# A change to a kernel

A Trainium2 kernel in Tile. Each change is traced through the code before it is run; then its result is given, and at the end why.

## The inputs

From the reference program:

~~~python
kernel_name = 'mk_gnn_ffn_d1_gnn_r8_42f988'
_drawn_inputs = setup_inputs
def setup_inputs(seed: int=0):
    np.random.seed(seed)
    _w = jnp.asarray
    def _rec_inputs():
        import jax
        import jax.numpy as jnp
        _gk = jax.random.key(seed)
        x = -0.0006008 + 1.001 * jax.random.normal(jax.random.fold_in(_gk, 1), (6250, 256), jnp.float32)
        src = jax.random.randint(jax.random.fold_in(_gk, 2), (100000,), 0, 6250, jnp.int32)
        dst = jax.random.randint(jax.random.fold_in(_gk, 3), (100000,), 0, 6250, jnp.int32)
        _o = jnp.argsort(dst, stable=True)
        src = src[_o]
        dst = dst[_o]
        return (x, src, dst)
    x, src, dst = _rec_inputs()
    def _L0_gnn_setup():
        import jax, jax.numpy as jnp
        import numpy as np
        N_NODES = 1250
        key = jax.random.key(seed)
        k1, k2, k3, k4 = jax.random.split(key, 4)
        h = jax.random.normal(k1, (N_NODES, 256), dtype=jnp.float32)
        edge_index = jax.random.randint(k2, (2, 40000), 0, N_NODES, dtype=jnp.int64)
        W = jax.random.normal(k3, (256, 512), dtype=jnp.float32) * (1.0 / np.sqrt(512.0))
        b = jax.random.normal(k4, (256,), dtype=jnp.float32) * 0.01
        return {'h': h, 'edge_index': edge_index, 'W': W, 'b': b}
    _L0_gnn_all = _L0_gnn_setup()
    _L0_gnn_in = {k: v for k, v in _L0_gnn_all.items() if k in ('W', 'b')}
    del _L0_gnn_all
    def _L0_ffn_setup():
        import jax, jax.numpy as jnp
        import numpy as np
        E = 8
        K = 2
        D = 256
        H = 512
        DOUT = 256
        EPS = 1e-05
        key = jax.random.key(seed)
        ks = jax.random.split(key, 9)
        s = 0.02
        return {'x': jax.random.normal(ks[0], (4, 1024, D), jnp.float32), 'gamma': 1.0 + 0.05 * jax.random.normal(ks[1], (D,), jnp.float32), 'beta': 0.05 * jax.random.normal(ks[2], (D,), jnp.float32), 'Wr': 0.01 * jax.random.normal(ks[3], (D, E), jnp.float32), 'br': jnp.zeros((E,), jnp.float32), 'W1': s * jax.random.normal(ks[4], (E, D, H), jnp.float32), 'b1': s * jax.random.normal(ks[5], (E, H), jnp.float32), 'W2': s * jax.random.normal(ks[6], (E, H, DOUT), jnp.float32), 'b2': s * jax.random.normal(ks[7], (E, DOUT), jnp.float32)}
    _L0_ffn_all = _L0_ffn_setup()
    _L0_ffn_in = {k: v for k, v in _L0_ffn_all.items() if k in ('gamma', 'beta', 'Wr', 'br', 'W1', 'b1', 'W2', 'b2')}
    del _L0_ffn_all
    return {'x': x, 'src': src, 'dst': dst, 'L0_gnn_W': _L0_gnn_in['W'], 'L0_gnn_b': _L0_gnn_in['b'], 'L0_ffn_gamma': _L0_ffn_in['gamma'], 'L0_ffn_beta': _L0_ffn_in['beta'], 'L0_ffn_Wr': _L0_ffn_in['Wr'], 'L0_ffn_br': _L0_ffn_in['br'], 'L0_ffn_W1': _L0_ffn_in['W1'], 'L0_ffn_b1': _L0_ffn_in['b1'], 'L0_ffn_W2': _L0_ffn_in['W2'], 'L0_ffn_b2': _L0_ffn_in['b2']}
def setup_inputs(seed=0):
    import zlib
    import numpy as np
    out = dict(_drawn_inputs(seed))
    spreads = {'L0_ffn_br': (0.0, 0.1)}
    factors = {'L0_gnn_b': 7.441,
     'L0_ffn_gamma': 7.443,
     'L0_ffn_beta': 6.444,
     'L0_ffn_b1': 8.0,
     'L0_ffn_b2': 5.237}
    for name, (base, spread) in spreads.items():
        noise = np.random.default_rng([zlib.crc32(name.encode()), seed]).standard_normal(out[name].shape)
        drawn = base * np.exp(spread * noise) if base else spread * noise
        out[name] = jnp.asarray(drawn.astype(out[name].dtype))
    for name, factor in factors.items():
        out[name] = (out[name] * factor).astype(out[name].dtype)
    return out
~~~

## The kernel

This version passes the check below. Parts that the changes do not touch are left out, as marked.

~~~python
from contextlib import ExitStack
import concourse.bass as bass
import concourse.tile as tile
from concourse import mybir
from concourse.masks import make_identity
from concourse._compat import with_exitstack
F32 = mybir.dt.float32
I32 = mybir.dt.int32
AF = mybir.ActivationFunctionType
ALU = mybir.AluOpType
AX = mybir.AxisListType
PSUM = bass.MemoryType.PSUM
DRAM = bass.MemoryType.DRAM
ET = mybir.EngineType
P = 128
EPS = 1e-5
C = 14
TB = 4
UB = 2
TG = 4
CW = 8
CAP = 64
XT = 3
GB = 3
XG = 16
@with_exitstack
def gnn_ffn_kernel(ctx: ExitStack, tc: tile.TileContext, x, x_cols, src, dst, gw_t, gb, gamma, beta,
                   wr, br, w1, b1, w2, b2, out):
    nc = tc.nc
    N, D = x.shape
    E = src.shape[0]
    NX, H = w1.shape[0], w1.shape[2]
    KD, KH = D // P, H // P
    NT = -(-N // P)
    TAIL = N - (NT - 1) * P
    EW = C * P
    W = -(-E // EW)
    WF = E // EW
    ER = E - WF * EW
    DA = D + 1
    HR = NT * P
    sizes = [TG] + [CW] * ((W - 4 * TG) // CW) + [TG] * 3
    assert sum(sizes) == W
    chunks = [(sum(sizes[:i]), n) for i, n in enumerate(sizes)]
    def share(nw):
        return P * nw // TG
    def more_at(nw):
        return NX * share(nw) + CAP
    def slot_number(nw):
        return more_at(nw) + XT * P
    SC = slot_number(CW) + CAP
    const = ctx.enter_context(tc.tile_pool(name="const", bufs=1))
    small = ctx.enter_context(tc.tile_pool(name="small", bufs=3))
    ps = ctx.enter_context(tc.tile_pool(name="ps", bufs=2, space=PSUM))
    dram = ctx.enter_context(tc.tile_pool(name="dram", bufs=1, space=DRAM))
    z_d = dram.tile([HR, D], F32, name="z_d")
    u_d = dram.tile([HR, D], F32, name="u_d")
    sums_d = [dram.tile([P, DA], F32, name=f"sums_d{i}") for i in range(2)]
    y_d = [dram.tile([slot_number(nw), D], F32, name=f"y_d{i}") for i, (_, nw) in enumerate(chunks)]
    AR = -(-(N + EW) // P)
    x1_d = dram.tile([W * P, D], F32, name="x1_d")
    acc_d = dram.tile([AR * P, DA], F32, name="acc_d")
    ident = const.tile([P, P], F32, name="ident")
    make_identity(nc, ident)
    ones = const.tile([P, P], F32, name="ones")
    nc.vector.memset(ones, 1.0)
    before = const.tile([P, NX, NX], F32, name="before")
    cols = ps.tile([P, 2 * P], F32, name="cols", bufs=1)
    lane = const.tile([P, 1], F32, name="lane")
    col = cols[:, :P]
    upper = const.tile([P, P], F32, name="upper")
    fast_pools = ctx.enter_context(ExitStack())
    edges = fast_pools.enter_context(tc.tile_pool(name="edges", bufs=1))
    rstd_x = edges.tile([P, NT], F32, name="rstd_x")
    u_pools = fast_pools.enter_context(ExitStack())
    u_pool = u_pools.enter_context(tc.tile_pool(name="u", bufs=2))
    x_t = u_pool.tile([P, NT, KD, P], F32, name="x_t", bufs=1)
    gc = u_pool.tile([P, 2 * KD, D], F32, name="gc", bufs=1)
    early_pools = ctx.enter_context(ExitStack())
    early = early_pools.enter_context(tc.tile_pool(name="early", bufs=2, side="right"))
    gw_sb = early.tile([P, 2 * KD, D], F32, name="gw_sb", bufs=1)
# ... lines 82 to 86 left out
    ej = early.tile([P, NX, NX], I32, name="ej", bufs=1)
    nc.gpsimd.iota(ej, pattern=[[-1, NX], [1, NX]], base=0, channel_multiplier=0)
    coli = early.tile([P, 2 * P], I32, name="coli", bufs=1)
    nc.gpsimd.iota(coli, pattern=[[1, 2 * P]], base=0, channel_multiplier=0)
    lanei = early.tile([P, 1], I32, name="lanei", bufs=1)
    nc.gpsimd.iota(lanei, pattern=[[1, 1]], base=0, channel_multiplier=1)
    def constants():
        nc.vector.tensor_scalar(before, ej, 0.0, None, op0=ALU.is_lt)
        nc.vector.tensor_copy(cols, coli)
        nc.vector.tensor_copy(lane, lanei)
        nc.vector.tensor_scalar(upper, col, lane, None, op0=ALU.is_gt)
    def root(a, n, width):
        r = small.tile([P, width], F32, name="root")
        nc.scalar.activation(r[:, :n], a[:, :n], AF.Sqrt)
        return r
    def rsqrt(y, a, r, n, width):
        nc.vector.reciprocal(y[:, :n], r[:, :n])
        t = small.tile([P, width], F32, name="newton")
        nc.vector.tensor_mul(t[:, :n], y[:, :n], y[:, :n])
        nc.vector.tensor_mul(t[:, :n], t[:, :n], a[:, :n])
        nc.vector.tensor_scalar(t[:, :n], t[:, :n], -0.5, 1.5, op0=ALU.mult, op1=ALU.add)
        nc.vector.tensor_mul(y[:, :n], y[:, :n], t[:, :n])
    def statistics(mv, t):
        st = small.tile([P, 6], F32, name="st")
        nc.vector.bn_stats(st, t)
        nc.vector.bn_aggr(mv, st)
    class Group:
        pass
    def load_x(pool, name, t0, n, width, bufs):
        full = n - 1 if t0 + n == NT and TAIL < P else n
        xt = pool.tile([P, width, D], F32, name=name, bufs=bufs)
        if full < n:
            nc.vector.memset(xt[:, full, :], 0.0)
            nc.sync.dma_start(xt[:TAIL, full, :], x[(t0 + full) * P:N, :])
        step = 1 if t0 == 0 and width == TB else TB
        for i in range(0, full, step):
            m = min(step, full - i)
            nc.sync.dma_start(xt[:, i:i + m, :],
                              x[(t0 + i) * P:(t0 + i + m) * P, :].rearrange("(t p) d -> p t d", p=P))
        return xt
    def rows_of(d, t0, n):
        return d[t0 * P:(t0 + n) * P, :].rearrange("(t p) d -> p t d", p=P)
    def center_weights(h):
        pc = ps.tile([P, D], F32, name="pm")
        for k in range(KD):
            nc.tensor.matmul(pc, ones, gw_sb[:, h * KD + k, :], start=(k == 0), stop=(k == KD - 1))
        for k in range(KD):
            nc.vector.scalar_tensor_tensor(gc[:, h * KD + k, :], pc, -1.0 / D, gw_sb[:, h * KD + k, :],
                                           op0=ALU.mult, op1=ALU.add)
    def product(t0, n, k0):
        pz = ps.tile([P, 2, D], F32, name="ph")
        for i in range(n):
            for k in range(KD):
                nc.tensor.matmul(pz[:, i, :], x_t[:, t0 + i, k, :], gc[:, k0 + k, :],
                                 start=(k == 0), stop=(k == KD - 1))
        return pz
    def z_statistics(t0, some):
        n = min(TB, NT - t0)
        if 0 in some:
            mvs[t0] = small.tile([P, TB, 2], F32, name="mv")
        for i in some:
            if i < n:
                statistics(mvs[t0][:, i, :], xts[t0][:, i, :])
    def z_deviations(t0):
        n = min(TB, NT - t0)
        a = small.tile([P, TB], F32, name="var_eps")
        nc.vector.tensor_scalar(a[:, :n], mvs[t0][:, :n, 1], EPS, None, op0=ALU.add)
        rsqrt(rstd_x[:, t0:t0 + n], a, root(a, n, TB), n, TB)
    def z_block(t0, between):
        n = min(TB, NT - t0)
        after = t0 + TB
        zt = early.tile([P, TB, D], F32, name="zt", bufs=3)
        for i in range(0, n, 2):
            m = min(2, n - i)
            pz = product(t0 + i, m, KD)
            for j in range(m):
                t = t0 + i + j
                nc.scalar.activation(zt[:, i + j, :], pz[:, j, :], AF.Identity, scale=rstd_x[:, t:t + 1])
            if i + m == n or t0 >= blocks[-3]:
                i0 = i if t0 >= blocks[-3] else 0
                nc.sync.dma_start(rows_of(z_d, t0 + i0, i + m - i0), zt[:, i0:i + m, :])
            if after in blocks:
                z_statistics(after, range(i, i + 2))
            if between:
                between.pop(0)()
        if after in blocks:
            z_deviations(after)
    src_i = const.tile([P, W, C], I32, name="src_i")
    dst_i = const.tile([P, W, C], I32, name="dst_i")
    wrong = const.tile([P, 6], F32, name="wrong")
    def load_edges():
        parts = []
        for idx, name in ((dst, "dst_r"), (src, "src_r")):
            r = early.tile([W, EW], I32, name=name, bufs=1)
            if ER:
                if idx is dst:
                    nc.gpsimd.iota(r, pattern=[[1, EW]], base=N, channel_multiplier=0)
                else:
                    nc.gpsimd.memset(r, 0)
                nc.sync.dma_start(r[WF:, :ER], idx[WF * EW:E].rearrange("(g j) -> g j", g=1))
            nc.sync.dma_start(r[:WF, :], idx[:WF * EW].rearrange("(g j) -> g j", g=WF))
            parts.append(r)
        follow = early.tile([W, 1], I32, name="follow", bufs=1)
        nc.vector.memset(follow, N + EW)
        nc.sync.dma_start(follow[:W - 1, :], bass.AP(tensor=dst.tensor, offset=dst.offset + EW,
                                                       ap=[[EW, W - 1], [1, 1]]))
        return parts, follow
    def place_edges(parts, follow):
        HC = C // 2
        fs = []
        for r, name in zip(parts, ("dst_f", "src_f")):
            f = early.tile([W, EW], F32, name=name, bufs=1)
            nc.gpsimd.tensor_copy(f, r)
            fs.append(f)
        def turn_edges(f, to, c0):
            pt = ps.tile([P, HC, W], F32, name="pm")
            for c in range(HC):
                nc.tensor.transpose(pt[:, c, :], f[:, (c0 + c) * P:(c0 + c + 1) * P], ident[:W, :W])
            nc.vector.tensor_copy(to.rearrange("p g c -> p c g")[:, c0:c0 + HC, :], pt)
        QE = EW // 4
        down = early.tile([W, QE], F32, name="down", bufs=1)
        def compare(i):
            at, n = i * QE, QE if i < 3 else QE - 1
            if i == 0:
                nc.vector.memset(wrong, 0.0)
            nc.vector.tensor_tensor(down[:, :n], fs[0][:, at + 1:at + 1 + n], fs[0][:, at:at + n], op=ALU.is_lt)
            if n < QE:
                nc.vector.tensor_tensor(down[:, n:], follow, fs[0][:, EW - 1:], op=ALU.is_lt)
            nc.vector.reduce_sum(wrong[:W, i:i + 1], down, axis=AX.X)
        return [lambda f=f, to=to, c0=c0: turn_edges(f, to, c0)
                for f, to in ((fs[1], src_i), (fs[0], dst_i)) for c0 in range(0, C, HC)], [lambda i=i: compare(i) for i in range(4)]
    start_i = edges.tile([1, W], I32, name="start_i")
    span_i = edges.tile([1, W], I32, name="span_i")
    bases = edges.tile([P, 2, W + 1], F32, name="bases")
    token = edges.tile([P, W], F32, name="token")
    tail_i = edges.tile([P, 2], I32, name="tail_i")
    wrongs = const.tile([1, 1], F32, name="wrongs")
    def place_windows():
        rows = early.tile([1, 2, W + 1], F32, name="rows", bufs=1)
        nc.vector.tensor_copy(rows[:, 0, :W], base_i)
        nc.vector.memset(rows[:, 0, 0:1], 0.0)
        nc.vector.memset(rows[:, 0, W:], float(N))
        nc.vector.memset(rows[:, 1, W:], 0.0)
        nc.vector.tensor_tensor(rows[:, 1, :W], rows[:, 0, 1:], rows[:, 0, :W], op=ALU.subtract)
        furthest = early.tile([1, W], F32, name="furthest", bufs=1)
        nc.vector.tensor_scalar(furthest, cols[0:1, :W], float(P - 1), float(N - P), op0=ALU.mult, op1=ALU.min)
        nc.vector.tensor_tensor(start_i, rows[:, 0, :W], furthest, op=ALU.min)
        nc.vector.tensor_scalar(span_i, rows[:, 1, :W], 0.0, float(P - 1), op0=ALU.max, op1=ALU.min)
        pb = ps.tile([P, 2, W + 1], F32, name="py", bufs=1)
        nc.tensor.matmul(pb, ones[0:1, :], rows, start=True, stop=True)
        nc.vector.tensor_copy(bases, pb)
    def place_rows():
        nc.vector.tensor_scalar(token, bases[:, 1, :W], lane, None, op0=ALU.is_gt)
        tail_f = early.tile([P, 2], F32, name="tail_f", bufs=1)
        nc.vector.tensor_tensor(tail_f[:, 0:1], bases[:, 0, W - 1:W], lane, op=ALU.add)
        nc.vector.tensor_scalar(tail_f[:, 1:2], tail_f[:, 0:1], float(N - 1), None, op0=ALU.min)
        nc.vector.tensor_copy(tail_i, tail_f)
    def check_windows():
        wide = early.tile([P, W], F32, name="wide", bufs=1)
        nc.vector.tensor_scalar(wide[:, :W - 1], bases[:, 1, :W - 1], float(P - 1), None, op0=ALU.is_gt)
        nc.vector.tensor_scalar(wide[:, W - 1:], bases[:, 1, W - 1:W], float(P), None, op0=ALU.is_gt)
        nc.vector.reduce_sum(wrong[:, 4:5], wide, axis=AX.X)
        nc.vector.tensor_scalar(wrong[:, 5:6], bases[:, 0, W - 2:W - 1], float(N - P), None, op0=ALU.is_gt)
    def sum_wrongs():
        pw = ps.tile([1, 6], F32, name="py", bufs=1)
        nc.tensor.matmul(pw, ones[:, 0:1], wrong, start=True, stop=True)
        nc.vector.reduce_sum(wrongs, pw, axis=AX.X)
    def u_stages():
        def load(B):
            B.x = load_x(u_pool, "xu", B.first, B.n, UB, 4)
        def one(B):
            B.ut = u_pool.tile([P, UB, D], F32, name="u_t", bufs=3)
            nc.vector.tensor_tensor(B.ut[:, :B.n, :], B.x[:, :B.n, :],
                                    gb_sb[:, None, :].to_broadcast([P, B.n, D]), op=ALU.add)
        def two(B):
            pu = product(B.first, B.n, 0)
            for i in range(B.n):
                t = B.first + i
                nc.vector.scalar_tensor_tensor(B.ut[:, i, :], pu[:, i, :], rstd_x[:, t:t + 1], B.ut[:, i, :],
                                               op0=ALU.mult, op1=ALU.add)
        def put(B):
            nc.sync.dma_start(rows_of(u_d, B.first, B.n), B.ut[:, :B.n, :])
        pairs = []
        for t0 in range(0, NT, UB):
            B = Group()
            B.first, B.n = t0, min(UB, NT - t0)
            pairs.append(B)
        for B in pairs[:3]:
            load(B)
        def step(t):
            if t + 3 < len(pairs):
                load(pairs[t + 3])
            if t < len(pairs):
                one(pairs[t])
                two(pairs[t])
            if t > 0:
                put(pairs[t - 1])
        return [lambda t=t: step(t) for t in range(len(pairs) + 1)]
    blocks = list(range(0, NT, TB))
    mvs, xts = {}, {}
    def load_block(t0):
        n = min(TB, NT - t0)
        xts[t0] = load_x(early, "xt", t0, n, TB, 6)
        nc.sync.dma_start(x_t[:, t0:t0 + n], x_cols[:, t0:t0 + n])
    base_i = early.tile([1, W], I32, name="base_i", bufs=1)
    for t0 in blocks[:4]:
        load_block(t0)
    edge_parts = load_edges()
    gb_sb = u_pool.tile([P, D], F32, name="gb_sb", bufs=1)
    nc.sync.dma_start(gb_sb, bass.AP(tensor=gb.tensor, offset=gb.offset, ap=[[0, P], [1, D]]))
    nc.sync.dma_start(base_i, bass.AP(tensor=dst.tensor, offset=dst.offset, ap=[[0, 1], [EW, W]]))
    steps, checks = place_edges(*edge_parts)
    steps = [constants, lambda: center_weights(0)] + steps + [place_windows, place_rows, *checks, check_windows, sum_wrongs]
    center_weights(1)
    z_statistics(0, range(TB))
    z_deviations(0)
    for t0 in blocks:
        if t0 + 4 * TB in blocks:
            load_block(t0 + 4 * TB)
        elif t0 == blocks[-3]:
            u_tasks = u_stages()
        z_block(t0, steps if t0 >= blocks[3] else None)
    assert not steps
    zero = u_pool.tile([CAP, D], F32, name="zero", bufs=1)
    nc.vector.memset(zero, 0.0)
    early_pools.close()
    br_sb = const.tile([P, NX], F32, name="br_sb")
    gamma_sb = const.tile([P, KD], F32, name="gamma_sb")
    beta_sb = const.tile([P, KD], F32, name="beta_sb")
    wr_sb = const.tile([P, KD, NX], F32, name="wr_sb")
    b1_sb = const.tile([P, NX, KH], F32, name="b1_sb")
    b2_sb = const.tile([P, NX, D], F32, name="b2_sb")
    def all_rows(row, dims):
        return bass.AP(tensor=row.tensor, offset=row.offset, ap=[[0, P], *dims])
    loads = [(br_sb, all_rows(br, [[1, NX]])), (gamma_sb, gamma),
             (beta_sb, beta), (wr_sb, wr.rearrange("(k p) e -> p k e", p=P)), (b1_sb, b1),
             (b2_sb, all_rows(b2, [[D, NX], [1, D]]))]
    loads += [(y_d[i][NX * share(nw):more_at(nw), :], zero) for i, (_, nw) in enumerate(chunks)]
    def weights(pool):
        w1_sb = pool.tile([P, NX, KD, H], F32, name="w1_sb", bufs=1)
        w2_sb = pool.tile([P, NX, KH, D], F32, name="w2_sb", bufs=1)
        parts = [(w1_sb[:, e], w1[e].rearrange("(k p) h -> p k h", p=P)) for e in range(NX)]
        parts += [(w2_sb[:, e], w2[e].rearrange("(k p) d -> p k d", p=P)) for e in range(NX)]
        return w1_sb, w2_sb, parts
    xg = [edges.tile([P, DA], F32, name=f"xg{i}") for i in range(XG)]
    for g in xg:
        nc.vector.memset(g[:, D:], 1.0)
    def variances(G):
        n = G.n
        G.a = small.tile([P, TG], F32, name="var_eps4")
        nc.vector.tensor_scalar(G.a[:, :n], G.mv[:, :n, 1], 1.0 + EPS, EPS * EPS, op0=ALU.mult, op1=ALU.add)
    def norms(G, work):
        n = G.n
        y = small.tile([P, TG], F32, name="rstd")
        rsqrt(y, G.a, G.root, n, TG)
        G.xn = []
        for i in range(n):
            xn = work.tile([P, D], F32, name="xn", bufs=min(n, TG))
            nc.vector.tensor_scalar(xn, G.x1[i], G.mv[:, i, 0:1], y[:, i:i + 1],
                                    op0=ALU.subtract, op1=ALU.mult)
            G.xn.append(xn)
        G.xn_t = work.tile([P, KD, TG, P], F32, name="xn_t", bufs=1)
    def roots(G):
        G.root = root(G.a, G.n, TG)
    def turn(G, k):
        pt = ps.tile([P, TG, P], F32, name="pm")
        for i in range(G.n):
            nc.tensor.transpose(pt[:, i, :], G.xn[i][:, k * P:(k + 1) * P], ident)
        nc.scalar.activation(G.xn_t[:, k, :G.n, :], pt[:, :G.n, :], AF.Identity,
                             bias=beta_sb[:, k:k + 1], scale=gamma_sb[:, k:k + 1])
    def route(G, work):
        n = G.n
        pl = ps.tile([P, TG, NX], F32, name="pm")
# ... lines 360 to 363 left out
        lg = small.tile([P, TG, NX], F32, name="lg", bufs=2)
        nc.vector.tensor_tensor(lg[:, :n], pl[:, :n], br_sb[:, None, :].to_broadcast([P, n, NX]),
                                op=ALU.add)
        top = small.tile([P, TG], F32, name="top")
        nc.vector.reduce_max(top[:, :n], lg[:, :n], axis=AX.X)
        less = small.tile([P, TG, NX], F32, name="less", bufs=2)
# ... lines 370 to 374 left out
        ahead = small.tile([P, TG, NX, NX], F32, name="ahead", bufs=1)
# ... lines 376 to 378 left out
        above = small.tile([P, TG, NX, NX], F32, name="above", bufs=1)
        nc.vector.tensor_tensor(above[:, :n], other, own, op=ALU.is_gt)
        nc.vector.tensor_add(above[:, :n], above[:, :n], ahead[:, :n])
        G.rank = work.tile([P, TG, NX], F32, name="rank", bufs=2)
        nc.vector.reduce_sum(G.rank[:, :n], above[:, :n], axis=AX.X)
    def exps(G):
        G.ex = small.tile([P, TG, NX], F32, name="ex", bufs=2)
        nc.scalar.activation(G.ex[:, :G.n], G.less[:, :G.n], AF.Exp)
    def weigh(G, work):
        n = G.n
        nc.vector.scalar_tensor_tensor(G.ex[:, :n], G.rank[:, :n], 2.0, G.ex[:, :n],
                                       op0=ALU.is_lt, op1=ALU.mult)
        total = small.tile([P, TG], F32, name="wsum")
        nc.vector.reduce_sum(total[:, :n], G.ex[:, :n], axis=AX.X)
        nc.vector.reciprocal(total[:, :n], total[:, :n])
        G.w = work.tile([P, TG, NX], F32, name="w", bufs=GB)
        nc.vector.tensor_tensor(G.w[:, :n], G.ex[:, :n], total[:, :n, None].to_broadcast([P, n, NX]),
                                op=ALU.mult)
    work = fast_pools.enter_context(tc.tile_pool(name="work", bufs=2, side="right"))
    HC = C // 2
    xs = work.tile([P, CW * KD * 2 * P + CAP], F32, name="xs", bufs=1)
    for n in {CW, sizes[0]}:
        nc.vector.memset(xs[:, n * KD * 2 * P:n * KD * 2 * P + CAP], 0.0)
    def window_rows(g):
        r = nc.values_load(start_i[0:1, g:g + 1], engines=(ET.SP,), min_val=0, max_val=N - P,
                           skip_runtime_bounds_check_because="clamped to it")
        return bass.ds(r, P)
    def gather(g, c):
        nc.gpsimd.indirect_dma_start(
            out=xg[(g * C + c) % XG][:, :D], out_offset=None, in_=z_d[:, :],
            in_offset=bass.IndirectOffsetOnAxis(ap=src_i[:, g, c:c + 1], axis=0))
    def hot_tiles(V, c):
        if c == 0:
            V.rel = small.tile([P, C], F32, name="rel")
            nc.vector.tensor_scalar(V.rel, dst_i[:, V.g, :], bases[:, 0, V.g:V.g + 1], None, op0=ALU.subtract)
        hot = work.tile([P, HC, P], F32, name="hot")
        V.hot.append(hot)
        nc.vector.tensor_tensor(hot, col[:, None, :].to_broadcast([P, HC, P]),
                                V.rel[:, c:c + HC, None].to_broadcast([P, HC, P]), op=ALU.is_equal)
    def add_edges(V, c):
        if c == 0:
            V.pS = ps.tile([P, DA], F32, name="pS")
        nc.tensor.matmul(V.pS, V.hot[c // HC][:, c % HC, :], xg[(V.g * C + c) % XG],
                         start=(c == 0), stop=(c == C - 1))
    def shared_row(V):
        if V.g > 0:
            nc.vector.tensor_tensor(V.pS[0:1, :], V.pS[0:1, :], V.before.row, op=ALU.add)
    def keep_sums(V):
        V.sums = work.tile([P, DA], F32, name="sums", bufs=1)
        nc.scalar.activation(V.sums, V.pS, AF.Copy)
    def put_sums(V):
        if V.g < W - 1:
            nc.sync.dma_start(sums_d[V.g % 2], V.sums)
    def share_row(V):
        if V.g < W - 1:
            r = nc.values_load(span_i[0:1, V.g:V.g + 1], engines=(ET.SP,), min_val=0, max_val=P - 1,
                               skip_runtime_bounds_check_because="clamped to it")
            V.row = work.tile([1, DA], F32, name="row", bufs=1)
            nc.sync.dma_start(V.row, sums_d[V.g % 2][bass.ds(r, 1), :])
    def load_u(V):
        V.x1 = work.tile([P, D], F32, name="x1", bufs=TG)
        if V.g < W - 1:
            nc.sync.dma_start(V.x1, u_d[window_rows(V.g), :])
        else:
            nc.gpsimd.indirect_dma_start(
                out=V.x1, out_offset=None, in_=u_d[:, :],
                in_offset=bass.IndirectOffsetOnAxis(ap=tail_i[:, 1:2], axis=0))
    def window_x1(V):
        rdeg = small.tile([P, 1], F32, name="rdeg")
        nc.vector.tensor_scalar(rdeg, V.pS[:, D:], 1.0, None, op0=ALU.max)
        nc.vector.reciprocal(rdeg, rdeg)
        nc.vector.scalar_tensor_tensor(V.x1, V.pS[:, :D], rdeg, V.x1, op0=ALU.mult, op1=ALU.add)
        nc.sync.dma_start(x1_d[V.g * P:(V.g + 1) * P, :], V.x1)
    def choices(G):
        n = G.n
        both = G.both = small.tile([P, 2, TG, NX], F32, name="both", bufs=2)
        nc.vector.scalar_tensor_tensor(both[:, 0], G.rank, 2.0,
                                       token[:, G.first:G.first + n, None].to_broadcast([P, n, NX]),
                                       op0=ALU.is_lt, op1=ALU.mult)
        less = small.tile([P, TG, NX, NX], F32, name="ahead", bufs=1)
        nc.vector.tensor_tensor(less, both[:, 0, :, None, :].to_broadcast([P, n, NX, NX]),
                                before[:, None, :, :].to_broadcast([P, n, NX, NX]), op=ALU.mult)
        nc.vector.reduce_sum(both[:, 1], less, axis=AX.X)
    def count_tokens(G, K, j0):
        n, both = G.n, G.both
        pc = ps.tile([P, 3, TG, NX], F32, name="pm")
# ... lines 465 to 467 left out
        place = work.tile([P, TG, NX], F32, name="place", bufs=GB)
        nc.vector.scalar_tensor_tensor(place, pc[:, 2], 1.0, both[:, 0], op0=ALU.add, op1=ALU.mult)
        G.place = place
        q = small.tile([P, TG, NX], F32, name="q", bufs=2)
        nc.vector.tensor_tensor(q, both[:, 0], pc[:, 1], op=ALU.mult)
        nc.vector.tensor_add(q, q, place)
        q2 = G.to = small.tile([P, 2, TG], F32, name="q2", bufs=2)
        for r in range(2):
            mine = small.tile([P, TG, NX], F32, name="mine", bufs=2)
# ... lines 477 to 479 left out
    def one_hot_slots(G, i):
        to = work.tile([P, 2 * P], F32, name="to", bufs=3)
        nc.vector.tensor_scalar(to, cols, G.to[:, 0, i:i + 1], None, op0=ALU.is_equal)
        nc.vector.scalar_tensor_tensor(to, cols, G.to[:, 1, i:i + 1], to, op0=ALU.is_equal, op1=ALU.add)
        G.one_hot[i] = to
    def sort_tokens(G, i, j):
        px = ps.tile([P, KD, 2 * P], F32, name="pm")
        for k in range(KD):
            nc.tensor.matmul(px[:, k, :], G.xn[i][:, k * P:(k + 1) * P], G.one_hot[i], start=True, stop=True)
        for k in range(KD):
            at = (j * KD + k) * 2 * P
            nc.scalar.activation(xs[:, at:at + 2 * P], px[:, k, :], AF.Identity,
                                 bias=beta_sb[:, k:k + 1], scale=gamma_sb[:, k:k + 1])
    def share_runs(K):
        nw = K.nw
        K.count_e = K.count[:, 0, :nw, :].rearrange("o j e -> o e j")
        runs = K.runs_f = small.tile([1, NX, CW, 2], F32, name="runs", bufs=2)
        for e0 in range(0, NX, NX // 2):
            some = slice(e0, e0 + NX // 2)
            part = small.tile([1, NX // 2, CW, CW], F32, name="above", bufs=1)
# ... lines 500 to 503 left out
        over = K.over = small.tile([1, NX, CW], F32, name="over", bufs=1)
        nc.vector.tensor_add(over[:, :, :nw], runs[:, :, :nw, 0], K.count_e)
        nc.vector.tensor_scalar(over[:, :, :nw], over[:, :, :nw], float(share(nw)), None, op0=ALU.is_gt)
        within = small.tile([1, NX, CW], F32, name="within", bufs=1)
        nc.vector.scalar_tensor_tensor(within[:, :, :nw], over[:, :, :nw], 0.0, K.count_e,
                                       op0=ALU.is_equal, op1=ALU.mult)
        K.kept = small.tile([1, NX], F32, name="kept", bufs=1)
        nc.vector.reduce_sum(K.kept, within[:, :, :nw], axis=AX.X)
    def place_runs(K):
        nw, runs = K.nw, K.runs_f
        rest = small.tile([1, NX], F32, name="rest", bufs=1)
        nc.vector.reduce_sum(rest, K.count_e, axis=AX.X)
        nc.vector.tensor_tensor(rest, rest, K.kept, op=ALU.subtract)
        tiles = K.tiles = small.tile([1, 2, NX], F32, name="tiles", bufs=1)
        more = small.tile([1, NX, CW], F32, name="within", bufs=1)
# ... lines 519 to 521 left out
        lower8 = small.tile([1, NX, NX], F32, name="lower8", bufs=1)
# ... lines 523 to 525 left out
        shift = small.tile([1, NX], F32, name="shift", bufs=1)
# ... lines 527 to 529 left out
        at = small.tile([1, NX, CW], F32, name="within", bufs=1)
# ... lines 531 to 537 left out
        K.runs = work.tile([1, NX, CW, 2], I32, name="runs_i")
        nc.vector.tensor_copy(K.runs[:, :, :nw, :], runs[:, :, :nw, :])
    def tile_experts(K):
        tiles = K.tiles
        cmp = small.tile([1, XT, NX], F32, name="cmp", bufs=1)
        end = small.tile([1, NX], F32, name="end", bufs=1)
# ... lines 544 to 546 left out
        of = small.tile([1, XT], F32, name="of", bufs=1)
        nc.vector.reduce_sum(of, cmp, axis=AX.X)
        K.expert = work.tile([1, XT], I32, name="expert_i")
        nc.vector.tensor_scalar(K.expert, of, float(NX - 1), None, op0=ALU.min)
        high = small.tile([1, 3], F32, name="high", bufs=1)
# ... lines 552 to 556 left out
    def find_rows(K):
        nw = K.nw
        pr = ps.tile([P, NX, CW], F32, name="pm")
        nc.tensor.matmul(pr[:, :, :nw], ones[0:1, :], K.runs_f[:, :, :nw, 0], start=True, stop=True)
        for i0, G in zip(range(0, nw, TG), K.groups):
            G.rows = work.tile([P, 2, TG], I32, name="rows_i", bufs=W // TG)
            G.w2 = work.tile([P, 2, TG], F32, name="w2", bufs=W // TG)
            row = small.tile([P, TG, NX], F32, name="q", bufs=2)
# ... lines 565 to 568 left out
            rows_f = small.tile([P, 2, TG], F32, name="rows_f", bufs=2)
            for r in range(2):
                for what, to in ((row, rows_f), (G.w, G.w2)):
                    mine = small.tile([P, TG, NX], F32, name="mine", bufs=2)
# ... lines 573 to 575 left out
    def copy_runs(K, e, j0, nw):
        if e == 0 and j0 == 0:
            assert K.index < 2 or Ks[K.index - 2].left == 0
            if K.index < 2:
                xe.append(slots.tile([P, KD, SC], F32, name=f"xe{K.index}", bufs=1))
# ... lines 581 to 593 left out
    def expert_stages(K):
        S, UE = share(K.nw), 2 * P // share(K.nw)
        def hidden(U, h):
            if h == 0:
                U.hid = slots.tile([P, KH, 2 * P], F32, name="hid")
            ph = ps.tile([P, KH // 2, 2 * P], F32, name="ph")
# ... lines 600 to 612 left out
        def result(U, h):
            if h == 0:
                U.py = ps.tile([P, 2, D], F32, name="py", bufs=1)
            for c in range(KH):
                nc.tensor.matmul(U.py[:, h, :], U.hid[:, c, h * P:(h + 1) * P], w2_sb[:, U.e + h * UE // 2, c, :],
                                 start=(c == 0), stop=(c == KH - 1))
            if h == 1:
                ys = slots.tile([P, 2, D], F32, name="rows", bufs=3)
                nc.vector.tensor_tensor(ys, U.py, b2_sb[:, U.e:U.e + UE, :].to_broadcast([P, 2, D]), op=ALU.add)
                nc.sync.dma_start(y_d[K.index][U.e * S:U.e * S + 2 * P, :].rearrange("(t p) d -> p t d", p=P), ys)
                K.left -= 1
        def one(T):
# ... lines 625 to 630 left out
            ph = ps.tile([P, H], F32, name="ph")
# ... lines 632 to 635 left out
            T.pre = slots.tile([P, H], F32, name="rows", bufs=3)
            nc.vector.tensor_copy(T.pre, ph)
        def two(T):
            pt = ps.tile([P, KH, P], F32, name="ph")
            for c in range(KH):
                nc.tensor.transpose(pt[:, c, :], T.pre[:, c * P:(c + 1) * P], ident)
            T.hid = slots.tile([P, KH, 2 * P], F32, name="hid")
            for c in range(KH):
                nc.scalar.activation(T.hid[:, c, :P], pt[:, c, :], AF.Gelu,
                                     bias=b1_sb[:, bass.ds(T.e, 1), c:c + 1].rearrange("p a c -> p (a c)"))
        def three(T):
            py = ps.tile([P, 2, D], F32, name="py", bufs=1)
            for c in range(KH):
                nc.tensor.matmul(py[:, 0, :], T.hid[:, c, :P],
                                 w2_sb[:, bass.ds(T.e, 1), c, :].rearrange("p a d -> p (a d)"),
                                 start=(c == 0), stop=(c == KH - 1))
            ys = slots.tile([P, 2, D], F32, name="rows", bufs=3)
            nc.vector.tensor_tensor(ys[:, 0, :], py[:, 0, :],
                                    b2_sb[:, bass.ds(T.e, 1), :].rearrange("p a d -> p (a d)"), op=ALU.add)
            at = more_at(K.nw) + T.first * P
            nc.sync.dma_start(y_d[K.index][at:at + P, :], ys[:, 0, :])
            K.left -= 1
        items = []
        for e in range(0, NX, UE):
            U = Group()
            U.e = e
            items.append([[(1.8 if UE == 1 else 2.0, lambda U=U, h=h: hidden(U, h)) for h in range(2)],
                          [(1.75, lambda U=U, h=h: result(U, h)) for h in range(2)]])
        for i in range(XT):
            T = Group()
            T.first = i
            items.append([[(1.7, lambda T=T: one(T))], [(0.5, lambda T=T: two(T))], [(1.75, lambda T=T: three(T))]])
        K.left = len(items)
        return [(us, f, K) for t in range(len(items) + 2) for d in range(3)
                if 0 <= t - d < len(items) and d < len(items[t - d]) for us, f in items[t - d][d]]
    def spare():
        nonlocal spares
        spares += 1
        return xg[(W * C + spares - 1) % XG][:, :D]
    def store(K, j, o):
        g = K.first + j
        if g < W - 1:
            nc.sync.dma_start(out[window_rows(g), :], o)
        else:
            nc.gpsimd.indirect_dma_start(
                out=out[:, :], out_offset=bass.IndirectOffsetOnAxis(ap=tail_i[:, 0:1], axis=0),
                in_=o, in_offset=None, bounds_check=N - 1, oob_is_err=False)
    def gather_rows(K, j, V):
        g = K.first + j
        gathered = now >= W * C - XG
        V.o = spare() if gathered else slots.tile([P, D], F32, name="o", bufs=1)
        nc.sync.dma_start(V.o, x1_d[g * P:(g + 1) * P, :])
        G, i = K.groups[j // TG], j % TG
        V.y2 = [spare() if gathered else slots.tile([P, D], F32, name="y2", bufs=2) for _ in range(2)]
        for r in range(2):
            nc.gpsimd.indirect_dma_start(
                out=V.y2[r], out_offset=None, in_=y_d[K.index][:, :],
                in_offset=bass.IndirectOffsetOnAxis(ap=G.rows[:, r, i:i + 1], axis=0))
    def add_rows(K, j, V):
        G, i = K.groups[j // TG], j % TG
        for r in range(2):
            nc.vector.scalar_tensor_tensor(V.o, V.y2[r], G.w2[:, r, i:i + 1], V.o, op0=ALU.mult, op1=ALU.add)
        store(K, j, V.o)
    hundreds = edges.tile([1, CW], F32, name="hundreds")
    nc.vector.tensor_scalar(hundreds, cols[0:1, :CW], float(P), None, op0=ALU.mult)
    tasks, later, xe, Ks, sums, adds = [], {}, [], [], [], []
    slots, w1_sb, w2_sb = None, None, None
    now, spent, rate, clock, due, spares = None, 0.0, 0.0, 0.0, 0.0, 0
    ends = [(first + n) * C - 1 for first, n in chunks]
    class Steps:
        def __init__(self, index):
            nw, short = chunks[index][1], index >= len(chunks) - 2
            if short:
                self.x1, self.var, self.roots, self.norms, self.turn = 2, 4, 5, 7, 10
                self.route, self.exps, self.weigh, self.choices, self.count = 13, 15, 16, 17, 19
                self.hot, self.sort, self.each, self.tiles, self.copied, self.pace = 22, 25, 1, 22, 28, 1
            else:
                self.x1, self.var, self.roots, self.norms, self.turn = 3, 6, 8, 11, 15
                self.route, self.exps, self.weigh, self.choices, self.count = 20, 22, 24, 25, 29
                self.hot, self.sort, self.each, self.tiles, self.copied, self.pace = 32, 36, 2, 34, 44, 1.5
            self.placed = self.copied + int(NX * nw // TG * self.pace) + 1
    steps_of = [Steps(i) for i in range(len(chunks))]
    def deadline(index):
        if index + 1 == len(chunks):
            return None
        t = ends[index + 1] + steps_of[index + 1].placed
        if chunks[index][1] > chunks[index + 1][1] or index == len(chunks) - 3:
            t = ends[index + 2] + steps_of[index + 2].copied - 4
        return t
    def at(t, f, *args):
        later.setdefault(max(t, now), []).append(lambda: f(*args))
    def window_done(V, G, K, t):
        i, j, S = V.g - G.first, V.g - K.first, steps_of[K.index]
        G.x1.append(V.x1)
        shared_row(V)
        at(t + 1, keep_sums, V)
        at(t + 4, put_sums, V)
        at(t + 8, share_row, V)
        at(t + S.x1, window_x1, V)
        at(t + S.x1, statistics, G.mv[:, i, :], V.x1)
        if i < TG - 1:
            return
        at(t + S.var, variances, G)
        at(t + S.roots, roots, G)
        at(t + S.norms, norms, G, work)
        for k in range(KD):
            at(t + S.turn + k, turn, G, k)
        at(t + S.route, route, G, work)
        at(t + S.exps, exps, G)
        at(t + S.weigh, weigh, G, work)
        at(t + S.choices, choices, G)
        at(t + S.count, count_tokens, G, K, j - i)
        G.one_hot = [None] * TG
        for m in range(TG):
            at(t + S.hot + S.each * m, one_hot_slots, G, m)
            at(t + S.sort + S.each * m, sort_tokens, G, m, j - i + m)
        if j == K.nw - 1:
            at(t + S.tiles, share_runs, K)
            at(t + S.tiles + S.each, place_runs, K)
            at(t + S.tiles + 2 * S.each, tile_experts, K)
            for n in range(NX * K.nw // TG):
                e, j0 = divmod(n * TG, K.nw)
                at(t + S.copied + int(n * S.pace), copy_runs, K, e, j0, TG)
            at(t + S.copied + 1, find_rows, K)
            at(t + S.placed, start_experts, K)
    def start_experts(K):
        nonlocal rate
        tasks.extend(expert_stages(K))
        Ks.append(K)
        rate, total = 0.0, 0.0
        for L in Ks:
            total += sum(us for us, _, of in tasks if of is L)
            if L.left and deadline(L.index):
                rate = max(rate, 1.01 * total / (deadline(L.index) - now))
        if K.index == len(chunks) - 1:
            rate = 2.0
        sums.extend((K, j) for j in range(K.nw))
    def sum_rows():
# ... lines 774 to 777 left out
        while sums and not sums[0][0].left and clock >= due and left < 100:
# ... lines 779 to 781 left out
            V = Group()
# ... lines 783 to 786 left out
            due = clock + 12.0 if left >= XG else max(due, clock - 6.0) + (4.0 if left > 0 else 2.4)
    def after(t):
        nonlocal now, spent, clock
        now = t
# ... lines 791 to 801 left out
    def new_window(g, V_before):
        V = Group()
        V.g, V.before, V.hot = g, V_before, []
        hot_tiles(V, 0)
        return V
    V = new_window(0, None)
# ... lines 808 to 812 left out
    for index, (first, nw) in enumerate(chunks):
        K = Group()
        K.index, K.first, K.nw, K.groups = index, first, nw, []
        K.count = work.tile([1, 2, CW, NX], F32, name="count")
        for g in range(first, first + nw):
            if g % TG == 0:
                G = Group()
                G.n, G.first, G.x1 = TG, g, []
                G.mv = small.tile([P, TG, 2], F32, name="mv4", bufs=2)
                K.groups.append(G)
            if g > 0:
                V = V_next
            for c in range(C):
# ... lines 826 to 836 left out
                if u_tasks and t % 2 == 0:
                    u_tasks.pop(0)()
                    if not u_tasks:
                        u_pools.close()
                        slots = fast_pools.enter_context(tc.tile_pool(name="slots", bufs=2))
# ... lines 842 to 854 left out
    wrong_i = const.tile([1, 1], I32, name="wrong_i")
# ... lines 856 to 859 left out
    with tc.If(wrong_r > 0), tc.tile_pool(name="gp", bufs=1) as gp:
        w1_sb, w2_sb, parts = weights(gp)
        for to, what in parts:
            nc.sync.dma_start(to, what)
        zeros = gp.tile([P, DA], F32, name="zeros")
# ... lines 865 to 867 left out
        lower = gp.tile([P, P], F32, name="lower")
        nc.vector.tensor_scalar(lower, col, lane, None, op0=ALU.is_lt)
        with tc.For_i(0, W * C) as j:
            idx = gp.tile([P, 2], I32, name="idx")
            for k, i in enumerate((src_i, dst_i)):
                nc.vector.tensor_copy(idx[:, k:k + 1], i.rearrange("p a b -> p (a b)")[:, bass.ds(j, 1)])
            ze = gp.tile([P, DA], F32, name="ze")
# ... lines 875 to 878 left out
            own = gp.tile([P, 1], F32, name="own")
            nc.vector.tensor_copy(own, idx[:, 1:2])
            pr = ps.tile([P, P], F32, name="pm")
            nc.tensor.transpose(pr, own.to_broadcast([P, P]), ident)
            same = gp.tile([P, P], F32, name="same")
            nc.vector.tensor_scalar(same, pr, own, None, op0=ALU.is_equal)
            earlier = gp.tile([P, P], F32, name="earlier")
            nc.vector.tensor_mul(earlier, same, lower)
            count = gp.tile([P, 1], F32, name="count")
            nc.vector.reduce_sum(count, earlier, axis=AX.X)
            spare = gp.tile([P, 1], F32, name="spare")
            nc.vector.scalar_tensor_tensor(spare, lane, float(N), own, op0=ALU.add, op1=ALU.subtract)
            nc.vector.scalar_tensor_tensor(spare, count, 0.0, spare, op0=ALU.is_gt, op1=ALU.mult)
            to = gp.tile([P, 1], I32, name="to")
            nc.vector.tensor_add(to, spare, own)
            pm = ps.tile([P, DA], F32, name="pS")
            nc.tensor.matmul(pm, same, ze, start=True, stop=True)
            merged = gp.tile([P, DA], F32, name="merged")
# ... lines 897 to 900 left out
        def node_tile(rows):
            G = Group()
            G.n = 1
            sums = gp.tile([P, DA], F32, name="sums")
            uw = gp.tile([P, D], F32, name="uw")
            nc.sync.dma_start(sums, acc_d[rows, :])
            nc.sync.dma_start(uw, u_d[rows, :])
            rdeg = gp.tile([P, 1], F32, name="rdeg")
            nc.vector.tensor_scalar(rdeg, sums[:, D:], 1.0, None, op0=ALU.max)
            nc.vector.reciprocal(rdeg, rdeg)
            acc = gp.tile([P, D], F32, name="acc")
            nc.vector.scalar_tensor_tensor(acc, sums[:, :D], rdeg, uw, op0=ALU.mult, op1=ALU.add)
            G.x1 = [acc]
            G.mv = gp.tile([P, 1, 2], F32, name="mv1")
# ... lines 915 to 923 left out
            for e in range(NX):
                hid = gp.tile([P, KH, P], F32, name="hid")
                for c in range(KH):
                    ph = ps.tile([P, P], F32, name="ph")
# ... lines 928 to 931 left out
                py = ps.tile([P, D], F32, name="py", bufs=1)
                for c in range(KH):
                    nc.tensor.matmul(py, hid[:, c, :], w2_sb[:, e, c, :], start=(c == 0), stop=(c == KH - 1))
                y = gp.tile([P, D], F32, name="y")
# ... lines 936 to 941 left out
def kernel(**inputs):
# ... lines 943 to 945 left out
    def columns(x):
        rows = np.concatenate([x, np.zeros((-len(x) % P, x.shape[1]), x.dtype)])
        return rows.reshape(-1, P, x.shape[1] // P, P).transpose(3, 0, 2, 1)
# ... lines 949 to 968 left out
    args = [nc.dram_tensor(k, v.shape, mybir.dt.from_np(v.dtype), kind="ExternalInput").ap()
            for k, v in arrays.items()]
    out = nc.dram_tensor("out_dram", a["x"].shape, F32, kind="ExternalOutput").ap()
# ... lines 972 to 976 left out
~~~

## The check

Each version is built for the chip and then run in the instruction-level simulator with its race detector on. The run must end, and the outputs must be finite and agree with the reference within bounds. A version can fail by a data race, a semaphore race, a deadlock, NaN or inf, wrong values, a read of memory that it has not written, or a refusal by the build. The simulator fills memory that was never written with NaN and refuses most reads of bytes that still belong to an earlier tile. Tile gives a tile its slot at its first write; tiles of one tag take their slots in the order in which the code first writes them, while other ready work may be reordered; a deadlock over slots is found when the kernel is built. The race detector takes semaphore waits and drains, with what follows from them, as order. Queue order serves between TensorE's matmuls and transposes, except in the row-tile case below; on another engine it does not order a compute instruction's write after an earlier compute instruction's read, whatever the distance. It also counts as data races, when nothing orders them, two engines on one PSUM bank and 32-partition quadrant, reads included; two matmuls from different row tiles of one tiling mode into one bank and quadrant; and two Pool instructions in which different Q7 cores both read or both write the same 16 partitions, the cores being counted from each operand's start partition. A wait on an engine's compute instruction covers its earlier compute instructions. Most reads of SBUF or PSUM bytes last written under another tensor's name are refused, padding included.

## Change 1, to the kernel above

~~~diff
--- before.py
+++ after.py
@@ -39,7 +39,7 @@
     ER = E - WF * EW
     DA = D + 1
     HR = NT * P
-    sizes = [TG] + [CW] * ((W - 4 * TG) // CW) + [TG] * 3
+    sizes = [CW] * ((W - 2 * TG) // CW) + [TG] * 2
     assert sum(sizes) == W
     chunks = [(sum(sizes[:i]), n) for i, n in enumerate(sizes)]
     def share(nw):
@@ -92,7 +92,7 @@
     nc.gpsimd.iota(lanei, pattern=[[1, 1]], base=0, channel_multiplier=1)
     def constants():
         nc.vector.tensor_scalar(before, ej, 0.0, None, op0=ALU.is_lt)
-        nc.vector.tensor_copy(cols, coli)
+        nc.scalar.activation(cols, coli, AF.Copy)
         nc.vector.tensor_copy(lane, lanei)
         nc.vector.tensor_scalar(upper, col, lane, None, op0=ALU.is_gt)
     def root(a, n, width):
@@ -140,21 +140,18 @@
                 nc.tensor.matmul(pz[:, i, :], x_t[:, t0 + i, k, :], gc[:, k0 + k, :],
                                  start=(k == 0), stop=(k == KD - 1))
         return pz
-    def z_statistics(t0, some):
-        n = min(TB, NT - t0)
-        if 0 in some:
-            mvs[t0] = small.tile([P, TB, 2], F32, name="mv")
+    def z_statistics(S, some):
+        if S.mv is None:
+            S.mv = small.tile([P, 2 * TB, 2], F32, name="mv", bufs=2)
         for i in some:
-            if i < n:
-                statistics(mvs[t0][:, i, :], xts[t0][:, i, :])
-    def z_deviations(t0):
-        n = min(TB, NT - t0)
-        a = small.tile([P, TB], F32, name="var_eps")
-        nc.vector.tensor_scalar(a[:, :n], mvs[t0][:, :n, 1], EPS, None, op0=ALU.add)
-        rsqrt(rstd_x[:, t0:t0 + n], a, root(a, n, TB), n, TB)
+            t = S.first + i
+            statistics(S.mv[:, i, :], xts[t - t % TB][:, t % TB, :])
+    def z_deviations(S):
+        a = small.tile([P, 2 * TB], F32, name="var_eps")
+        nc.vector.tensor_scalar(a[:, :S.n], S.mv[:, :S.n, 1], EPS, None, op0=ALU.add)
+        rsqrt(rstd_x[:, S.first:S.first + S.n], a, root(a, S.n, 2 * TB), S.n, 2 * TB)
     def z_block(t0, between):
         n = min(TB, NT - t0)
-        after = t0 + TB
         zt = early.tile([P, TB, D], F32, name="zt", bufs=3)
         for i in range(0, n, 2):
             m = min(2, n - i)
@@ -165,12 +162,10 @@
             if i + m == n or t0 >= blocks[-3]:
                 i0 = i if t0 >= blocks[-3] else 0
                 nc.sync.dma_start(rows_of(z_d, t0 + i0, i + m - i0), zt[:, i0:i + m, :])
-            if after in blocks:
-                z_statistics(after, range(i, i + 2))
+            if ahead:
+                ahead.pop(0)()
             if between:
                 between.pop(0)()
-        if after in blocks:
-            z_deviations(after)
     src_i = const.tile([P, W, C], I32, name="src_i")
     dst_i = const.tile([P, W, C], I32, name="dst_i")
     wrong = const.tile([P, 6], F32, name="wrong")
@@ -202,19 +197,25 @@
             pt = ps.tile([P, HC, W], F32, name="pm")
             for c in range(HC):
                 nc.tensor.transpose(pt[:, c, :], f[:, (c0 + c) * P:(c0 + c + 1) * P], ident[:W, :W])
-            nc.vector.tensor_copy(to.rearrange("p g c -> p c g")[:, c0:c0 + HC, :], pt)
+            nc.scalar.activation(to.rearrange("p g c -> p c g")[:, c0:c0 + HC, :], pt, AF.Copy)
         QE = EW // 4
-        down = early.tile([W, QE], F32, name="down", bufs=1)
+        down4 = early.tile([W, 4, QE], F32, name="down", bufs=1)
         def compare(i):
-            at, n = i * QE, QE if i < 3 else QE - 1
+            at, n, down = i * QE, QE if i < 3 else QE - 1, down4[:, i, :]
+            nc.gpsimd.tensor_tensor(down[:, :n], fs[0][:, at:at + n], fs[0][:, at + 1:at + 1 + n], op=ALU.subtract)
+        def descents(i):
+            down = down4[:, i, :]
             if i == 0:
                 nc.vector.memset(wrong, 0.0)
-            nc.vector.tensor_tensor(down[:, :n], fs[0][:, at + 1:at + 1 + n], fs[0][:, at:at + n], op=ALU.is_lt)
-            if n < QE:
-                nc.vector.tensor_tensor(down[:, n:], follow, fs[0][:, EW - 1:], op=ALU.is_lt)
-            nc.vector.reduce_sum(wrong[:W, i:i + 1], down, axis=AX.X)
+            if i == 3:
+                nc.vector.tensor_tensor(down[:, QE - 1:], fs[0][:, EW - 1:], follow, op=ALU.subtract)
+            nc.vector.reduce_max(wrong[:W, i:i + 1], down, axis=AX.X)
+            if i == 3:
+                nc.vector.tensor_scalar(wrong[:W, :4], wrong[:W, :4], 0.0, None, op0=ALU.is_gt)
+        for i in range(4):
+            compare(i)
         return [lambda f=f, to=to, c0=c0: turn_edges(f, to, c0)
-                for f, to in ((fs[1], src_i), (fs[0], dst_i)) for c0 in range(0, C, HC)], [lambda i=i: compare(i) for i in range(4)]
+                for f, to in ((fs[1], src_i), (fs[0], dst_i)) for c0 in range(0, C, HC)], [lambda i=i: descents(i) for i in range(4)]
     start_i = edges.tile([1, W], I32, name="start_i")
     span_i = edges.tile([1, W], I32, name="span_i")
     bases = edges.tile([P, 2, W + 1], F32, name="bases")
@@ -232,6 +233,8 @@
         nc.vector.tensor_scalar(furthest, cols[0:1, :W], float(P - 1), float(N - P), op0=ALU.mult, op1=ALU.min)
         nc.vector.tensor_tensor(start_i, rows[:, 0, :W], furthest, op=ALU.min)
         nc.vector.tensor_scalar(span_i, rows[:, 1, :W], 0.0, float(P - 1), op0=ALU.max, op1=ALU.min)
+        return rows
+    def spread_windows(rows):
         pb = ps.tile([P, 2, W + 1], F32, name="py", bufs=1)
         nc.tensor.matmul(pb, ones[0:1, :], rows, start=True, stop=True)
         nc.vector.tensor_copy(bases, pb)
@@ -296,16 +299,31 @@
     nc.sync.dma_start(gb_sb, bass.AP(tensor=gb.tensor, offset=gb.offset, ap=[[0, P], [1, D]]))
     nc.sync.dma_start(base_i, bass.AP(tensor=dst.tensor, offset=dst.offset, ap=[[0, 1], [EW, W]]))
     steps, checks = place_edges(*edge_parts)
-    steps = [constants, lambda: center_weights(0)] + steps + [place_windows, place_rows, *checks, check_windows, sum_wrongs]
+    placed_rows = []
+    steps = [constants, lambda: center_weights(0), *steps, lambda: placed_rows.append(place_windows()), checks[0],
+             lambda: spread_windows(placed_rows[0]), checks[1], place_rows, checks[2], check_windows, checks[3],
+             lambda: None, sum_wrongs]
     center_weights(1)
-    z_statistics(0, range(TB))
-    z_deviations(0)
+    ahead, t0 = [], 0
+    while t0 < NT:
+        S = Group()
+        S.first, S.n, S.mv = t0, min(TB if t0 < 2 * TB else 2 * TB, NT - t0), None
+        pieces = [lambda S=S, i=i: z_statistics(S, range(i, min(i + 2, S.n))) for i in range(0, S.n, 2)]
+        last = pieces.pop()
+        pieces.append(lambda S=S, last=last: (last(), z_deviations(S)))
+        if t0 == 0:
+            for f in pieces:
+                f()
+        else:
+            ahead += pieces
+        t0 += S.n
     for t0 in blocks:
         if t0 + 4 * TB in blocks:
             load_block(t0 + 4 * TB)
         elif t0 == blocks[-3]:
             u_tasks = u_stages()
         z_block(t0, steps if t0 >= blocks[3] else None)
+    assert not ahead
     assert not steps
     zero = u_pool.tile([CAP, D], F32, name="zero", bufs=1)
     nc.vector.memset(zero, 0.0)
@@ -710,9 +728,9 @@
                 self.route, self.exps, self.weigh, self.choices, self.count = 13, 15, 16, 17, 19
                 self.hot, self.sort, self.each, self.tiles, self.copied, self.pace = 22, 25, 1, 22, 28, 1
             else:
-                self.x1, self.var, self.roots, self.norms, self.turn = 3, 6, 8, 11, 15
-                self.route, self.exps, self.weigh, self.choices, self.count = 20, 22, 24, 25, 29
-                self.hot, self.sort, self.each, self.tiles, self.copied, self.pace = 32, 36, 2, 34, 44, 1.5
+                self.x1, self.var, self.roots, self.norms, self.turn = 3, 5, 7, 9, 13
+                self.route, self.exps, self.weigh, self.choices, self.count = 17, 19, 21, 22, 25
+                self.hot, self.sort, self.each, self.tiles, self.copied, self.pace = 28, 31, 2, 29, 39, 1.5
             self.placed = self.copied + int(NX * nw // TG * self.pace) + 1
     steps_of = [Steps(i) for i in range(len(chunks))]
     def deadline(index):
~~~

### Trace

1. The hunks, in order.
- `sizes` becomes `[CW] * ... + [TG] * 2`; touches `chunks`, `y_d`, the `xs` memsets, `Steps`, `deadline`.
- `cols` (PSUM, own tag) is now written by a ScalarE Copy from I32 `coli`.
- `z_statistics`/`z_deviations` take a group `S` of up to 8 tiles; tag "mv" becomes [P,8,2], bufs 2; "var_eps", "root", "newton" widen to 8.
- `z_block` pops `ahead` in place of the statistics calls.
- `turn_edges` evacuates `pt` (tag "pm") by ScalarE into I32 `src_i`/`dst_i`; `down4` [W,4,QE]; `compare` moves to GpSimd; `descents` writes `wrong`.
- `place_windows` returns `rows`; `spread_windows` holds the matmul into "py".
- `steps` reordered; the `ahead` list is built.
- Long `Steps` offsets shortened.

2. Constants. N=6250, NT=49, TAIL=106, EW=1792, W=56 (100000/1792=55.8), WF=55, QE=448, HC=7. New sizes: (56-8)//8=6, so [8]*6+[4,4]=56 and the assert holds. `blocks` = 0,4,…,48, 13 blocks. `{CW, sizes[0]}` is now {8}, so only columns 4096:4160 of `xs` are zeroed. For nw=4 the pad would be 2048:2112, the start of window j=4. `sort_tokens` of chunk 0 writes `xs[:, at:at + 2 * P]` for j=0..7, covering 0:4096, so those bytes are written and finite before any 4-window chunk. The old order also put its last three 4-window chunks after 8-window ones had overwritten that pad. The reads sit in `copy_runs`, left out.

3. Does `ahead` run out in time, and does each rstd precede its reader? Groups: first=0 (n=4, run at once), 4 (n=4), 8,16,24,32,40 (n=8), 48 (n=1). Pieces in `ahead`: 2+5·4+1=23. Pops: 12 blocks × 2 + 1 = 25 ≥ 23, so `assert not ahead` holds. Block k pops pieces 2k, 2k+1. Group 4 ends at piece 1 (block 0), read in block 1. Group 8: pieces 2–5, ends in block 2 (t0=8) at its second pop. Block 2 itself reads `rstd_x[:, t:t + 1]` for t=8,9 before its first pop and t=10,11 before its second.

4. Step 3 checked by hand, since it matters. z_block(0): i=0 pops piece 0 (tiles 4,5), i=2 pops piece 1 (tiles 6,7 and `z_deviations`, writing rstd 4:8). z_block(4): reads rstd 4..7, fine; i=0 pops piece 2 (tiles 8,9), i=2 pops piece 3 (tiles 10,11). Group 8 has `range(0, 8, 2)` = 4 pieces: 2,3,4,5, with `z_deviations(S)` bound only to piece 5. z_block(8), i=0: `pz = product(8, 2, KD)`, then `nc.scalar.activation(zt[:, 0, :], pz[:, 0, :], AF.Identity, scale=rstd_x[:, 8:9])` is traced before `ahead.pop(0)()` gives piece 4. Piece 5, which runs `rsqrt(rstd_x[:, 8:16], ...)`, comes after i=2's activations on tiles 10 and 11.

5. Is there another writer of `rstd_x[:, 8:12]` earlier? `rstd_x = edges.tile([P, NT], ...)` is written only through `rsqrt` in `z_deviations`; so far columns 0:4 (the `t0 == 0` branch) and 4:8 (piece 1). The group size is `TB if t0 < 2 * TB else 2 * TB`: t0=0→4, t0=4→4, t0=8→8 as 8<8 is false. The count stands. In program order the read of columns 8..11 precedes their write, so the dependency drawn is write-after-read: the reciprocal into 8:16 waits for those four activations. The read therefore meets bytes never written under `rstd_x` on every schedule. The tile has its slot, since columns 0:8 are already written, so the kernel builds.

6. Later groups. Group 16: pieces 6–9, popped in blocks 3 and 4 (t0=12,16), deviations at the end of block t0=16, again after tiles 16–19 were scaled. The same holds for 24, 32, 40 (pieces 18–21, blocks 9 and 10, t0=40 is block 10). Group 48: piece 22 in block 11, before block 12 reads it; sound. So tiles 8–11, 16–19, 24–27, 32–35, 40–43 take an unwritten scale.

7. What do those bytes hold? `edges` is opened before `u` and `early`, and `rstd_x` is its first tile; `const` and `small` stay open, and no SBUF pool has closed by then, so no earlier tile owned these bytes. They are memory never written, which the simulator fills with NaN rather than refusing as an earlier tile's. The activation computes `pz * NaN`, so `zt[:, 0:4, :]` of block 8 is NaN and `nc.sync.dma_start(rows_of(z_d, ...), zt...)` stores NaN in rows 1024:1536 of `z_d`. `gather` fetches rows by random `src`, with 20 of 49 tiles affected; `add_edges` contracts over 128 edges, and NaN times a zero one-hot is NaN, so every window's `pS` and `x1` turn NaN. The u path is unaffected: `two` reads rstd after the z loop. The root is a read of unwritten memory; its visible form is either a refusal of that read or a NaN in `zt`.

8. `xts` availability: piece 4 needs `xts[12]`, loaded among `blocks[:4]`; piece 22 needs `xts[48]`, loaded at t0=32. Tag "xt" has 6 slots; load of block t0+16 needs block t0-8 released, whose statistics ended by then. "mv" with 2 slots: group g+2 waits for the deviations of g, earlier on VectorE. No cycle.

9. `steps` length: 2+4+10=16... counted: constants, center, 4 turns, place_windows, check0, spread, check1, place_rows, check2, check_windows, check3, no-op, sum_wrongs = 16. Pops from block 3: 9×2+1=19 ≥ 16. `place_windows` reads `cols` after `constants`; `check_windows` writes `wrong[:, 4:6]` after the memset in `descents(0)`; `place_rows` follows `spread_windows`. Order is sound.

10. `compare` on GpSimd: SBUF fp32 operands, all from partition 0, so each Q7 core keeps its own 16 partitions; subtract is used. `down4[:, 3, 447]` is written by VectorE in `descents(3)` before its `reduce_max`. Sorted `dst` gives differences ≤ 0, so `is_gt` yields 0. `down4` adds 5376 bytes per partition to `early`; the total cannot be formed exactly with lines 82–86 left out.

11. ScalarE copies: I32→F32 into PSUM is a 4-byte write; F32→I32 of whole numbers below 8100 is exact. `cols` is then read only by VectorE after the write. `pt` has TensorE writes, then one ScalarE read, ordered by the tile dependency. Whether the builder takes an I32 activation output, the Trainium skill does not say.

12. Shorter `Steps`: x1 3 < var 5 < roots 7 < norms 9 < turn 13,14 < route 17 < exps 19 < weigh 21 < choices 22 < count 25 < hot 28+2m < sort 31+2m (last 37) < copied 39; `share_runs` at 29 follows count. "to" has 3 slots: hot m=3 at 34 follows sort m=0 at 31. The `copy_runs` assert depends on `after`, left out.

13. Weighing. The certain fault is step 4: the scale `rstd_x[:, 8:9]` is read before any write, on every schedule, early in the run. Build refusals over space, the I32 activation or the pacing assert are possible but not shown. Since the bytes were never owned by another tile, the NaN fill of step 7 makes NaN in `zt`, `z_d` and onward the likelier report, with a refused read of unwritten memory the close second. The forecast is failure by NaN.

Verdict before the run: it produces NaN or inf (chance of passing: 3 in 100).

### Result

The version read memory that it had not written, or went out of bounds.

~~~text
RuntimeError: Attempt to read data for sbuf tensor rstd_x_94 (id: 11) accessed memory that's uninitialized
~~~

## Trying a fix

Steps 4 to 6 found this: the uninitialized `rstd_x_94` is the scale read at column 8 before the group's last piece runs. A repair can finish each eight-tile group one block sooner; running the group at 4 at once shifts every later piece by two pops.

~~~diff
--- before.py
+++ after.py
@@ -312,5 +312,5 @@
         last = pieces.pop()
         pieces.append(lambda S=S, last=last: (last(), z_deviations(S)))
-        if t0 == 0:
+        if t0 < 2 * TB:
             for f in pieces:
                 f()
~~~

`ahead` now holds 21 pieces against 25 pops. Groups 8, 16, 24, 32 and 40 end in the blocks at 4, 12, 20, 28 and 36, and group 48 in the block at 40, each before its readers. The needed `xts` blocks are loaded by then, and no tile grows. The risk left is a race or wrong value in the new ScalarE copies, the Pool subtraction or the shorter `Steps`, hidden until now; a pass is likelier. Chance of passing: 85 in 100.

The patched version passed the check.

The pass confirms that every group's deviations are now traced before their readers, and that the kernel with the rest of the change meets the check; no hunk was tested alone, and the patched version was not run on a chip. It is a cure. It gives up tracing the statistics of tiles 4 to 7 inside block 0's loop. Popping more pieces before the block at 8 would serve too.

## Why change 1 failed

The rule comes from the message: when an activation reads as its scale SBUF bytes that no instruction has written, the simulator refuses the read, and does not pass their NaN on. Program order decides what such a read meets, since Tile draws no write-before-read dependency to a writer traced later. Before the change, `z_deviations(after)` at the end of each block wrote the next block's columns ahead of its activations.

By the code, a chip would scale 20 of 49 tiles by stale SBUF bytes and give wrong `z_d` rows (not run).

The trace in hindsight. The trace foresaw failure and found the cause, but named the wrong report: NaN instead of a refused read. Steps 4 to 6 decided the cause, and their counts hold.

Step 7 is false in "The activation computes `pz * NaN`" and in the NaN it follows from there into `z_d` and every window: the read of `rstd_x` was refused as uninitialized, so the run stopped there. Its closing sentence did leave room for that refusal. Step 13 is false in "NaN in `zt`, `z_d` and onward the likelier report" for the same reason.

Steps 2 and 12 rested on left-out lines (`copy_runs`, `after`). Those doubts, the space in step 10 and the I32 activation output in step 11 are settled for build and simulator, since the patched version keeps those lines and passes.

To carry over. When producer work is regrouped into larger batches and popped from a list inside the consumer loop, number the pieces and check that each batch's writing piece is traced before the first read of its columns; an assert that the list empties does not show this. Such a read of unwritten columns of an SBUF tile was refused here as uninitialized, before any NaN was reported.
